# A change to a kernel

A Trainium2 kernel in raw Bass. Each change is traced through the code before it is run; then its result is given, and at the end why.

## The inputs

From the reference program:

~~~python
kernel_name = 'mk_rec_standalone_d1_rec_r8_2739f8'
_drawn_inputs = setup_inputs
def setup_inputs(seed: int=0):
    np.random.seed(seed)
    _w = jnp.asarray
    def _rec_inputs():
        import jax
        import jax.numpy as jnp
        _rk = jax.random.key(seed)
        r_diag_idx = jax.random.randint(jax.random.fold_in(_rk, 1), (2048, 32, 8), 0, 12500, jnp.int32)
        r_proc_idx = jax.random.randint(jax.random.fold_in(_rk, 2), (2048, 32, 8), 0, 12500, jnp.int32)
        return (r_diag_idx, r_proc_idx)
    r_diag_idx, r_proc_idx = _rec_inputs()
    def _L0_rec_setup():
        import jax, jax.numpy as jnp
        import numpy as np
        def _pool(embedding, idx):
            e = embedding[idx]
            return e.mean(axis=2).sum(axis=1)
        def _lstm(x, W_ih, W_hh, b_ih, b_hh):
            H = W_hh.shape[1]
            gx = x @ W_ih.T + (b_ih + b_hh)
            def step(carry, gx_t):
                h, c = carry
                gates = gx_t + h @ W_hh.T
                i, f, g, o = jnp.split(gates, 4)
                i, f, o = (jax.nn.sigmoid(i), jax.nn.sigmoid(f), jax.nn.sigmoid(o))
                g = jnp.tanh(g)
                c = f * c + i * g
                h = o * jnp.tanh(c)
                return ((h, c), h)
            h0 = jnp.zeros((H,), x.dtype)
            c0 = jnp.zeros((H,), x.dtype)
            _, hs = jax.lax.scan(step, (h0, c0), gx)
            return hs
        key = jax.random.key(seed)
        ks = jax.random.split(key, 12)
        T, A, B = (1024, 32, 8)
        V, D = (12500, 128)
        H1, H2, C = (512, 256, 100)
        s = 0.05
        return {'diag_idx': jax.random.randint(ks[0], (T, A, B), 0, V), 'proc_idx': jax.random.randint(ks[1], (T, A, B), 0, V), 'embedding': jax.random.normal(ks[2], (V, D), jnp.float32) * s, 'W_ih': jax.random.normal(ks[3], (4 * H1, 2 * D), jnp.float32) * s, 'W_hh': jax.random.normal(ks[4], (4 * H1, H1), jnp.float32) * s, 'b_ih': jax.random.normal(ks[5], (4 * H1,), jnp.float32) * s, 'b_hh': jax.random.normal(ks[6], (4 * H1,), jnp.float32) * s, 'W1': jax.random.normal(ks[7], (H2, H1), jnp.float32) * s, 'b1': jax.random.normal(ks[8], (H2,), jnp.float32) * s, 'W_out': jax.random.normal(ks[9], (C, H2), jnp.float32) * s, 'b_out': jax.random.normal(ks[10], (C,), jnp.float32) * s}
    _L0_rec_all = _L0_rec_setup()
    _L0_rec_in = {k: v for k, v in _L0_rec_all.items() if k in ('embedding', 'W_ih', 'W_hh', 'b_ih', 'b_hh', 'W1', 'b1', 'W_out', 'b_out')}
    del _L0_rec_all
    return {'r_diag_idx': r_diag_idx, 'r_proc_idx': r_proc_idx, 'L0_rec_embedding': _L0_rec_in['embedding'], 'L0_rec_W_ih': _L0_rec_in['W_ih'], 'L0_rec_W_hh': _L0_rec_in['W_hh'], 'L0_rec_b_ih': _L0_rec_in['b_ih'], 'L0_rec_b_hh': _L0_rec_in['b_hh'], 'L0_rec_W1': _L0_rec_in['W1'], 'L0_rec_b1': _L0_rec_in['b1'], 'L0_rec_W_out': _L0_rec_in['W_out'], 'L0_rec_b_out': _L0_rec_in['b_out']}
def setup_inputs(seed=0):
    import zlib
    import numpy as np
    out = dict(_drawn_inputs(seed))
    spreads = {}
    factors = {}
    for name, (base, spread) in spreads.items():
        noise = np.random.default_rng([zlib.crc32(name.encode()), seed]).standard_normal(out[name].shape)
        drawn = base * np.exp(spread * noise) if base else spread * noise
        out[name] = jnp.asarray(drawn.astype(out[name].dtype))
    for name, factor in factors.items():
        out[name] = (out[name] * factor).astype(out[name].dtype)
    return out
~~~

## The kernel

This version passes the check below. Parts that the changes do not touch are left out, as marked.

~~~python
from contextlib import ExitStack
import concourse.bass as bass
from concourse import mybir
ALU = mybir.AluOpType
ACT = mybir.ActivationFunctionType
AX = mybir.AxisListType
F32 = mybir.dt.float32
BF16 = mybir.dt.bfloat16
I32 = mybir.dt.int32
I16 = mybir.dt.int16
P = 128
T = 2048
V, D = 12500, 128
POOLED = 256
MEAN_OVER = 8
HALVES = POOLED // P
ROWS = 2 * T
LO = 128
# ... lines 19 to 28 stand in the diff
STAGED = 4
H = 512
G4 = 4 * H
KH = H // P
NJ = H // P
CH = 32
L = T // CH
WARM = 52
# ... lines 37 to 42 stand in the diff
    with ctx:
        def sb(name, shape, dt):
            return ctx.enter_context(nc.sbuf_tensor(name, shape, dt))
        def sem(name):
            return ctx.enter_context(nc.semaphore(name))
# ... lines 48 to 55 stand in the diff
        ramp = sb("ramp", [P, LO], I16)
        ramp32 = counts[:, 0:2 * LO].bitcast(I32)
        ident = sb("ident", [P, P], F32)
        shift = sb("shift", [P, P], F32)
# ... lines 60 to 65 stand in the diff
        def tpart(n, k):
            return tparts_v[:, k * THI:(k + 1) * THI, n, :]
        def cnt(buf):
            return counts[:, buf * HI * BLOCK:(buf + 1) * HI * BLOCK].rearrange("p (h r) -> p h r", r=BLOCK)
        UC = UNIT * HALVES
        def lo_codes(buf):
            at = buf * UC * CODE
            return codes[:, at:at + UC * LO].rearrange("p (c v) -> p c v", v=LO)
        def hi_codes(buf):
            at = buf * UC * CODE + UC * LO
            return codes[:, at:at + UC * HI].rearrange("p (c v) -> p c v", v=HI)
        SW = THI * D
        late_stage = counts[:, HI * BLOCK:HI * BLOCK + 2 * (TCHUNKS - STAGED) * SW].bitcast(F32)
        def stage(k):
            if k < STAGED:
                return whh[:, k * SW:(k + 1) * SW]
# ... lines 82 to 91 stand in the diff
        taken = [0]
# ... lines 93 to 106 stand in the diff
        agree_row = carve(1)
        redo = carve(1).bitcast(I32)
        w1_sb = carve(KH * H2).rearrange("p (k n) -> p k n", k=KH)
        wo_sb = carve(2 * C).rearrange("p (k n) -> p k n", k=2)
        b1_sb = carve(2)
        bo_sb = carve(C)
        h1 = [carve(2 * 512).rearrange("p (m n) -> p m n", m=2) for _ in range(2)]
        out_sb = carve(T // P * C).rearrange("p (n c) -> p n c", c=C)
# ... lines 115 to 133 stand in the diff
        rest1_done, rest2_done = sem("rest1_done"), sem("rest2_done")
        ones_set, ident_set, shift_set, biassel_set = (sem(x) for x in ("ones_set", "ident_set", "shift_set",
                                                                         "biassel_set"))
        ramp_ready = sem("ramp_ready")
        blank = sem("blank")
        whh_in, wih_in, bias_in, head_in = sem("whh_in"), sem("wih_in"), sem("bias_in"), sem("head_in")
# ... lines 140 to 146 stand in the diff
        compare = sem("compare")
        compare_step = sem("compare_step")
# ... lines 149 to 151 left out
        h1_full = sem("h1_full")
        h1_ready = sem("h1_ready")
# ... lines 154 to 163 stand in the diff
                self.o = sem(name + "_o")
                self.terms = sem(name + "_terms")
                self.c = sem(name + "_c")
                self.h = sem(name + "_h")
# ... lines 168 to 176 stand in the diff
        block = ctx.enter_context(nc.Block())
        @block.sync
        def _(sp):
            def load_raw(b, buf):
                sp.dma_start(raw[:, buf, :], raw_idx[b]).then_inc(raw_in[buf], 16)
            load_raw(0, 0)
            load_raw(1, 1)
            full = table[0:(HI - 1) * LO, :].rearrange("(h l) d -> l h d", l=LO)
            for k in range(TCHUNKS):
                if k < TCHUNKS - 1:
                    sp.dma_start(stage(k).rearrange("p (h d) -> p h d", d=D),
                                 full[:, k * THI:(k + 1) * THI, :]).then_inc(table_in[k], 16)
                else:
                    sp.dma_start(stage(k)[:, 0:(THI - 1) * D].rearrange("p (h d) -> p h d", d=D),
                                 full[:, k * THI:HI - 1, :]).then_inc(table_in[k], 16)
# ... lines 192 to 209 stand in the diff
            sp.dma_start(b1_sb, b1).then_inc(head_in, 16)
            sp.dma_start(bo_sb[0:1, :], b_out).then_inc(head_in, 16)
            out_v = out.rearrange("(n p) c -> p n c", p=P)
            for n in range(4):
                sp.wait_ge(y_out, 4 * n + 4)
                sp.dma_start(out_v[:, 4 * n:4 * n + 4, :], out_sb[:, 4 * n:4 * n + 4, :]).then_inc(stored, 16)
            sp.wait_ge(stored, 16 * 4)
# ... lines 217 to 238 stand in the diff
                        pe.wait_ge(low_done, hi // THI + 1)
                    mm = nc.tensor.matmul(ps[:, X_BANK + par, 0:3 * D], c[:, hi, :], parts(hi),
                                          start=(hi == 0), stop=(hi == HI - 1))
                if u == of - 1:
                    mm.then_inc(x_full, 1)
            def turn(b, par):
# ... lines 245 to 343 stand in the diff
            def hidden(n):
                for m in range(2):
# ... lines 346 to 348 left out
                    for k in range(KH):
                        mm = nc.tensor.matmul(ps[:, q % 4, :], w1_sb[:, k, m * P:(m + 1) * P],
                                              hs_flat[:, k, 512 * n:512 * n + 512],
                                              start=(k == 0), stop=(k == KH - 1))
                    mm.then_inc(h1_full, 1)
            def head(n):
                pe.wait_ge(h1_ready, 2 * n + 2)
                for t in range(4):
# ... lines 357 to 361 left out
                    for m in range(2):
                        mm = nc.tensor.matmul(o, h1[n % 2][:, m, P * t:P * t + P], wo_sb[:, m, :],
                                              start=False, stop=(m == 1))
                    mm.then_inc(y_full, 1)
# ... lines 366 to 371 left out
        def _(act):
            def split(step):
                if step < TCHUNKS:
                    act.wait_ge(table_in[step], 32 if step == TCHUNKS - 1 else 16)
                    nc.scalar.activation(tpart(0, step), stage_v(step), ACT.Copy).then_inc(top_done, 1)
                if 0 <= step - 1 < TCHUNKS:
                    act.wait_ge(rest1_done, step)
                    nc.scalar.activation(tpart(1, step - 1), stage_v(step - 1), ACT.Copy).then_inc(mid_done, 1)
# ... lines 380 to 431 stand in the diff
                with redo_needed(act, 1):
                    with act.Fori(1, CH - 1) as n:
                        run(again, n * L)
                act.nop()
            act.wait_ge(head_in, 64)
            for n in range(4):
                if n >= 2:
                    act.wait_ge(y_full, 4 * (n - 1))
                for m in range(2):
                    q = 2 * n + m
                    act.wait_ge(h1_full, q + 1)
                    nc.scalar.activation(h1[n % 2][:, m, :], ps[:, q % 4, :], ACT.Relu,
                                         bias=b1_sb[:, m:m + 1]).then_inc(h1_ready, 1)
        @block.vector
        def _(dve):
            nc.vector.memset(biassel[:, :], 0.0).then_inc(biassel_zero, 1)
            dve.wait_ge(biassel_zero, 1)
            for q in range(3):
                last = nc.vector.memset(biassel[32 * q:32 * q + 2, :], 1.0)
            last.then_inc(biassel_set, 1)
# ... lines 452 to 454 left out
            def decode(b, buf):
                dve.wait_ge(raw_in[buf], 16 * b + 16)
                low16 = raw[:, buf, :].bitcast(I16).rearrange("p (c e) -> p c e", e=2)[:, :, 0:1]\
                    .to_broadcast([P, BLOCK * HALVES, 2])
                nc.vector.tensor_scalar(lo2[:, :, :], low16, LO - 1, None, ALU.bitwise_and).then_inc(decoded, 1)
                nc.vector.tensor_scalar(hi2[:, :, :], low16, 7, None, ALU.logical_shift_right).then_inc(decoded, 1)
            def one_hot(codes_v, n, pairs, u):
# ... lines 462 to 522 stand in the diff
                nc.vector.tensor_copy(start, ps[:, S_BANK, 0:2 * P]).then_inc(done, 1)
            def vote(n):
                dve.wait_ge(seam2, n + 1)
                nc.vector.tensor_tensor(diff, ps[:, S_BANK, 0:2 * P], start, ALU.subtract).then_inc(compare_step, 1)
                dve.wait_ge(compare_step, 3 * n + 1)
                nc.vector.tensor_tensor(sq, diff, diff, ALU.mult).then_inc(compare_step, 1)
                dve.wait_ge(compare_step, 3 * n + 2)
                nc.vector.tensor_scalar(agree, sq, TOL * TOL, None, ALU.is_le).then_inc(compare_step, 1)
# ... lines 531 to 541 stand in the diff
            with redo_needed(dve, 0):
                dve.wait_ge(main.kept, L + 2)
# ... lines 544 to 546 left out
                with redo_needed(dve, 1):
                    with dve.Fori(1, CH - 1) as n:
                        dve.wait_ge(again.kept, n * L + 2)
# ... lines 550 to 553 left out
            for y in range(T // P):
                dve.wait_ge(y_full, y + 1)
                nc.vector.tensor_copy(out_sb[:, y, :], ps[:, 4 + y % 2, 0:C]).then_inc(y_out, 1)
        @block.gpsimd
        def _(pool):
            nc.gpsimd.iota(ramp32, pattern=[[1, LO]], base=0, channel_multiplier=0).then_inc(ramp_ready, 1)
            nc.gpsimd.memset(stage(TCHUNKS - 1)[:, (THI - 1) * D:THI * D], 0.0).then_inc(tail_zero, 1)
# ... lines 561 to 564 left out
            nc.gpsimd.affine_select(out=ident[:, :], in_=ident[:, :], compare_op=ALU.not_equal, fill=1.0,
                                    base=0, pattern=[[-1, P]], channel_multiplier=1).then_inc(ident_set, 1)
            nc.gpsimd.affine_select(out=shift[:, :], in_=shift[:, :], compare_op=ALU.not_equal, fill=1.0,
                                    base=1, pattern=[[-1, P]], channel_multiplier=1).then_inc(blank, 1)
            pool.wait_ge(blank, 3)
            nc.gpsimd.memset(shift[:, :].rearrange("p (j c) -> p j c", c=CH)[:, :, 0:1], 0.0).then_inc(shift_set, 1)
            def rest(n, k, wait, done):
                pool.wait_ge(wait, k + 1)
                nc.gpsimd.tensor_tensor(stage_v(k), stage_v(k), tpart(n, k), ALU.subtract).then_inc(done, 1)
# ... lines 574 to 578 left out
            def sum_parts(b, par):
                pool.wait_ge(x_out, b + 1)
                top, mid, low = (xparts[:, par, n * D:(n + 1) * D] for n in range(3))
                nc.gpsimd.tensor_tensor(mid, mid, low, ALU.add).then_inc(x_half, 1)
                pool.wait_ge(x_half, b + 1)
                nc.gpsimd.tensor_tensor(top, top, mid, ALU.add).then_inc(x_summed, 1)
# ... lines 585 to 594 stand in the diff
                                          hT[1 - par].rearrange("p (k c) -> p k c", k=KH).unsqueeze(3))\
                        .then_inc(r.kept, 1)
            def keep_last(r, l, par):
                if r.keep:
                    h = hT[1 - par].rearrange("p (k c) -> p k c", k=KH).unsqueeze(3)
# ... lines 600 to 618 stand in the diff
                run(again, 0)
                with redo_needed(pool, 1):
                    with pool.Fori(1, CH - 1) as n:
                        run(again, n * L)
                pool.nop()
def kernel(r_diag_idx, r_proc_idx, L0_rec_embedding, L0_rec_W_ih, L0_rec_W_hh, L0_rec_b_ih, L0_rec_b_hh,
           L0_rec_W1, L0_rec_b1, L0_rec_W_out, L0_rec_b_out):
    import numpy as np
    import concourse.bacc as bacc
# ... lines 628 to 634 stand in the diff
    def tall(w):
        n = w.shape[0]
        return w.reshape(n, -1, P).transpose(2, 1, 0).reshape(P, -1)
# ... lines 638 to 657 left out
~~~

## The check

Each version is built for the chip and then run in the instruction-level simulator with its race detector on. The run must end, and the outputs must be finite and agree with the reference within bounds. A version can fail by a data race, a semaphore race, a deadlock, NaN or inf, wrong values, a read of memory that it has not written, or a refusal by the build. The simulator fills memory that was never written with NaN and refuses most reads of bytes that still belong to an earlier tile.

## Change 1, to the kernel above

~~~diff
--- before.py
+++ after.py
@@ -19,10 +19,8 @@
 HI = -(-V // LO)
 BLOCK = 128
 BLOCKS = ROWS // BLOCK
-UNIT = 16
+UNIT = 8
 UNITS = BLOCK // UNIT
-GROUP = 8
-GROUPS = BLOCK // GROUP
 CODE = LO + HI
 TCHUNKS = 7
 THI = HI // TCHUNKS
@@ -37,6 +35,9 @@
 TOL = 2.0 ** -19
 H2 = 256
 C = 100
+FIRST = L - WARM
+WARM_BLOCKS = WARM // 2
+HALF = UNITS // 2
 GIF, OUTG = (0, 0, 384), (1, 384, 128)
 def lstm_kernel(nc, raw_idx, table, w_ih, w_hh, b_ih, b_hh, w1, b1, w_out, b_out, out):
     ctx = ExitStack()
@@ -48,8 +49,9 @@
         tparts = sb("tparts", [P, 3 * HI * D], BF16)
         counts = sb("counts", [P, 2 * HI * BLOCK], BF16)
         codes = sb("codes", [P, 2 * UNIT * HALVES * CODE], BF16)
-        xT = sb("xT", [P, ROWS], F32)
         whh = sb("whh", [P, KH * G4], F32)
+        wih_sb = sb("wih", [P, 2 * G4], F32)
+        bias3 = sb("bias3", [P, G4], BF16)
         raw = sb("raw", [P, 2, BLOCK * HALVES], I32)
         lo2 = sb("lo2", [P, BLOCK * HALVES, 2], I16)
         hi2 = sb("hi2", [P, BLOCK * HALVES, 2], I16)
@@ -60,6 +62,8 @@
         biassel = sb("biassel", [P, CH], BF16)
         ones = sb("ones", [P, P], F32)
         xparts = sb("xparts", [P, 2, 3 * D], F32)
+        xT_new = sb("xT_new", [P, 2, BLOCK], F32)
+        xT_old = sb("xT_old", [P, 2, BLOCK], F32)
         tparts_v = tparts[:, :].rearrange("p (h n d) -> p h n d", n=3, d=D)
         def parts(hi):
             return tparts[:, hi * 3 * D:(hi + 1) * 3 * D]
@@ -82,10 +86,8 @@
             return late_stage[:, (k - STAGED) * SW:(k - STAGED + 1) * SW]
         def stage_v(k):
             return stage(k).rearrange("p (h d) -> p h d", d=D)
-        late = codes[:, :].bitcast(F32)
-        wih = late[:, 0:2 * G4].rearrange("p (k n) -> p k n", k=2)
-        bias = late[:, 2 * G4:3 * G4]
-        bias3 = codes[:, 6 * G4:7 * G4]
+        bias = whh[:, 0:G4]
+        wih = wih_sb[:, :].rearrange("p (k n) -> p k n", k=2)
         hs = counts[:, 0:2 * KH * T].bitcast(F32).rearrange("p (k c l) -> p k c l", k=KH, c=CH)
         hs_flat = counts[:, 0:2 * KH * T].bitcast(F32).rearrange("p (k t) -> p k t", k=KH)
         rest = tparts[:, :].bitcast(F32)
@@ -93,14 +95,15 @@
         def carve(n):
             taken[0] += n
             return rest[:, taken[0] - n:taken[0]]
-        gc = carve(2 * P)
-        sig_if = carve(2 * P)
-        products = carve(2 * P)
+        def tile(name, n):
+            return sb(name, [P, n], F32)[:, :]
+        gc = tile("gc", 2 * P)
+        sig_if = tile("sig_if", 2 * P)
+        products = tile("products", 2 * P)
         tanh_g, c_now = gc[:, 0:P], gc[:, P:2 * P]
-        sig_o, tanh_c, h_now = (carve(P) for _ in range(3))
-        hT = [carve(P) for _ in range(2)]
-        xs = [carve(2 * CH).rearrange("p (s c) -> p s c", s=2) for _ in range(2)]
-        start = carve(2 * P)
+        sig_o, tanh_c, h_now = (tile(name, P) for name in ("sig_o", "tanh_c", "h_now"))
+        hT = [tile(f"hT{i}", P) for i in range(2)]
+        start = tile("start", 2 * P)
         diff = carve(2 * P)
         sq = carve(2 * P)
         agree = carve(2 * P)
@@ -115,19 +118,28 @@
         whh_v = whh[:, :].rearrange("p (k n) -> p k n", k=KH)
         ps = ctx.enter_context(nc.psum_tensor("ps", [P, 8, 512], F32))
         X_BANK = 4
-        XT_BANK = 6
-        T_BANK, S_BANK = 6, 7
+        T_BANK = 6
+        S_BANK = 7
+        def xT_ps(par):
+            return ps[:, T_BANK, par * BLOCK:(par + 1) * BLOCK]
+        hT_ps = ps[:, T_BANK, 2 * P:3 * P]
+        def early(par):
+            return lambda rows, s: ps[rows, S_BANK, 0:3 * P] if s == 0 else ps[rows, X_BANK + par, 3 * P:4 * P]
+        def later(par):
+            return lambda rows, s: ps[rows, 2 * par + s, 0:(3 * P if s == 0 else P)]
+        EVERY = slice(0, P)
         raw_in = [sem(f"raw_in{i}") for i in range(2)]
         decoded = sem("decoded")
         codes_ready = sem("codes_ready")
-        group_full = sem("group_full")
-        group_out = sem("group_out")
+        counts_full = sem("counts_full")
+        counts_out = sem("counts_out")
         x_full = sem("x_full")
         x_out = sem("x_out")
         x_half = sem("x_half")
         x_summed = sem("x_summed")
         xT_full = sem("xT_full")
         xT_out = sem("xT_out")
+        xT_kept = [sem(f"xT_kept{i}") for i in range(2)]
         table_in = [sem(f"table_in{k}") for k in range(TCHUNKS)]
         tail_zero = sem("tail_zero")
         top_done, mid_done, low_done = sem("top_done"), sem("mid_done"), sem("low_done")
@@ -140,7 +152,7 @@
         bias_zero = sem("bias_zero")
         biassel_zero = sem("biassel_zero")
         bias_split = sem("bias_split")
-        zero_state = sem("zero_state")
+        warm_c_zero = sem("warm_c_zero")
         seam1 = sem("seam1")
         seam1_set = sem("seam1_set")
         seam2 = sem("seam2")
@@ -154,10 +166,11 @@
         y_full = sem("y_full")
         y_out = sem("y_out")
         stored = sem("stored")
+        x_dram = nc.dram_tensor("x_dram", (BLOCKS, P, BLOCK), F32, kind="Internal").ap()
         class Run:
-            def __init__(self, name, first, steps, keep):
-                self.first, self.steps, self.keep = first, steps, keep
-                self.xs_ready = sem(name + "_xs_ready")
+            def __init__(self, name, keep):
+                self.keep = keep
+                self.x_in = [sem(f"{name}_x_in{i}") for i in range(2)]
                 self.full = [sem(f"{name}_full{s}") for s in range(2)]
                 self.gif = sem(name + "_gif")
                 self.tc = sem(name + "_tc")
@@ -168,9 +181,9 @@
                 self.turned = sem(name + "_turned")
                 self.hT = sem(name + "_hT")
                 self.kept = sem(name + "_kept")
-        warm = Run("warm", L - WARM, WARM, False)
-        main = Run("main", 0, L, True)
-        again = Run("again", 0, L, True)
+        warm = Run("warm", False)
+        main = Run("main", True)
+        again = Run("again", True)
         def redo_needed(eng, n):
             eng.wait_ge(redo_set, n + 1)
             return eng.If(eng.value_load(redo[0:1, 0:1], min_val=0, max_val=1) > 0)
@@ -192,18 +205,48 @@
                     sp.wait_ge(tail_zero, 1)
                     sp.dma_start(stage(k)[0:V - (HI - 1) * LO, (THI - 1) * D:THI * D],
                                  table[(HI - 1) * LO:V, :]).then_inc(table_in[k], 16)
-            with sp.Fori(0, BLOCKS // 2 - 1) as i:
-                for buf in range(2):
-                    sp.wait_ge(decoded, i * 4 + 2 * buf + 2)
-                    load_raw(2 * i + buf + 2, buf)
-            sp.wait_ge(low_done, TCHUNKS)
-            sp.dma_start(whh[:, :], w_hh).then_inc(whh_in, 16)
-            sp.wait_ge(group_full, BLOCKS * GROUPS)
-            sp.dma_start(late[:, 0:2 * G4], w_ih).then_inc(wih_in, 16)
+            sp.dma_start(wih_sb[:, :], w_ih).then_inc(wih_in, 16)
             sp.wait_ge(bias_zero, 1)
             for q in range(3):
                 sp.dma_start(bias[32 * q:32 * q + 1, :], b_ih).then_inc(bias_in, 16)
                 sp.dma_start(bias[32 * q + 1:32 * q + 2, :], b_hh).then_inc(bias_in, 16)
+            def next_raw(b, buf):
+                sp.wait_ge(decoded, 2 * b + 2)
+                load_raw(b + 2, buf)
+            def keep_x(b, par, slot):
+                sp.wait_ge(xT_out, b + 1)
+                sp.dma_start(x_dram[slot], xT_new[:, par, :]).then_inc(xT_kept[par], 16)
+            for b in range(3):
+                next_raw(b, b % 2)
+                if b == 2:
+                    sp.wait_ge(bias_split, 5)
+                    sp.dma_start(whh[:, :], w_hh).then_inc(whh_in, 16)
+                    keep_x(0, 0, FIRST // 2)
+            with sp.Fori(0, WARM_BLOCKS // 2 - 1) as i:
+                for e in range(2):
+                    next_raw(2 * i + e + 3, 1 - e)
+                    keep_x(2 * i + e + 1, 1 - e, 2 * i + e + 1 + FIRST // 2)
+            for b in range(WARM_BLOCKS + 1, BLOCKS + 2):
+                if b + 2 < BLOCKS:
+                    next_raw(b, b % 2)
+                keep_x(b - 2, b % 2, (b - 2 + FIRST // 2) % (BLOCKS))
+            def run(r, base):
+                for m in range(2):
+                    sp.dma_start(xT_old[:, m, :], x_dram[m]).then_inc(r.x_in[m], 16)
+                with sp.Fori(1, L // 4) as i:
+                    for m in range(2):
+                        sp.wait_ge(r.full[1], base + 4 * i + 2 * m - 2)
+                        sp.dma_start(xT_old[:, m, :], x_dram[2 * i + m]).then_inc(r.x_in[m], 16)
+            for par in range(2):
+                sp.wait_ge(xT_kept[par], 16 * (BLOCKS // 2))
+            run(main, 0)
+            with redo_needed(sp, 0):
+                run(again, 0)
+                with redo_needed(sp, 1):
+                    with sp.Fori(1, CH - 1) as n:
+                        sp.wait_ge(again.full[1], n * L)
+                        run(again, n * L)
+                sp.nop()
             sp.wait_ge(x_full, BLOCKS)
             sp.dma_start(w1_sb, w1.rearrange("p (k n) -> p k n", k=KH)).then_inc(head_in, 16)
             sp.dma_start(wo_sb, w_out.rearrange("p (k n) -> p k n", k=2)).then_inc(head_in, 16)
@@ -217,22 +260,20 @@
         @block.tensor
         def _(pe):
             def histogram(b, u, first_block=False):
-                buf = u % 2
-                lo, hi = lo_codes(buf), hi_codes(buf)
+                lo, hi = lo_codes(u % 2), hi_codes(u % 2)
                 pe.wait_ge(codes_ready, b * UNITS + u + 1)
-                for g in range(UNIT // GROUP):
-                    if not (first_block and u == 0):
-                        pe.wait_ge(group_out, b * GROUPS + 2 * u + g - 1)
-                    for r in range(GROUP):
-                        at = HI * (r % 4)
-                        for half in range(HALVES):
-                            col = (g * GROUP + r) * HALVES + half
-                            mm = nc.tensor.matmul(ps[:, 2 * g + r // 4, at:at + HI], lo[:, col, :], hi[:, col, :],
-                                                  start=(half == 0), stop=(half == HALVES - 1))
-                    mm.then_inc(group_full, 1)
+                if not (first_block and u < 2):
+                    pe.wait_ge(counts_out, b * UNITS + u - 1)
+                for r in range(UNIT):
+                    at = HI * (r % 4)
+                    for half in range(HALVES):
+                        col = r * HALVES + half
+                        mm = nc.tensor.matmul(ps[:, 2 * (u % 2) + r // 4, at:at + HI], lo[:, col, :], hi[:, col, :],
+                                              start=(half == 0), stop=(half == HALVES - 1))
+                mm.then_inc(counts_full, 1)
             def pool_slice(b, par, u, of, table_waits=False):
                 if u == 0:
-                    pe.wait_ge(group_out, b * GROUPS + GROUPS)
+                    pe.wait_ge(counts_out, b * UNITS + UNITS)
                 c = cnt(par)
                 for hi in range(HI * u // of, HI * (u + 1) // of):
                     if table_waits and (hi % THI == 0 or hi == HI * u // of):
@@ -245,99 +286,132 @@
                 pe.wait_ge(x_summed, b + 1)
                 nc.tensor.transpose(ps[:, XT_BANK, par * BLOCK:(par + 1) * BLOCK], xparts[:, par, 0:D],
                                     ident[:, :]).then_inc(xT_full, 1)
-            for u in range(UNITS):
-                histogram(0, u, first_block=True)
-            pe.wait_ge(ident_set, 1)
-            for u in range(UNITS):
-                histogram(1, u)
-                pool_slice(0, 0, u, UNITS, table_waits=True)
-            with pe.Fori(0, BLOCKS // 2 - 1) as i:
-                for par in range(2):
-                    for u in range(UNITS):
-                        histogram(2 * i + par + 2, u)
-                        pool_slice(2 * i + par + 1, 1 - par, u, UNITS)
-                        if u == 2:
-                            turn(2 * i + par, par)
-            pool_slice(BLOCKS - 1, 1, 0, 2)
-            turn(BLOCKS - 2, 0)
-            pool_slice(BLOCKS - 1, 1, 1, 2)
-            turn(BLOCKS - 1, 1)
             def quad(j):
                 return slice(CH * j, CH * j + CH)
-            def bias_part(par, seg):
+            def bias_part(place, seg):
                 s, c0, n = seg
                 for j in range(NJ):
-                    nc.tensor.matmul(ps[quad(j), 2 * par + s, 0:n], biassel[:, :],
+                    nc.tensor.matmul(place(quad(j), s), biassel[:, :],
                                      bias3[:, j * 512 + c0:j * 512 + c0 + n], start=True, stop=False)
-            def x_part(par, seg):
+            def x_part(place, seg, x, ks=(0, 1)):
                 s, c0, n = seg
-                for k in range(2):
+                for k in ks:
                     for j in range(NJ):
-                        nc.tensor.matmul(ps[quad(j), 2 * par + s, 0:n], xs[par][:, k, :],
+                        nc.tensor.matmul(place(quad(j), s), x[:, CH * k:CH * k + CH],
                                          wih[:, k, j * 512 + c0:j * 512 + c0 + n], start=False, stop=False)
-            def h_part(r, par, seg):
+            def h_part(r, place, seg, par):
                 s, c0, n = seg
                 for k in range(KH):
                     for j in range(NJ):
-                        mm = nc.tensor.matmul(ps[quad(j), 2 * par + s, 0:n], hT[par][:, CH * k:CH * k + CH],
+                        mm = nc.tensor.matmul(place(quad(j), s), hT[par][:, CH * k:CH * k + CH],
                                               whh_v[:, k, j * 512 + c0:j * 512 + c0 + n],
                                               start=False, stop=(k == KH - 1))
                 mm.then_inc(r.full[s], 1)
-            def step(r, s, par, more):
-                h_part(r, par, GIF)
-                h_part(r, par, OUTG)
-                if more:
-                    bias_part(1 - par, OUTG)
-                    bias_part(1 - par, GIF)
-                    pe.wait_ge(r.xs_ready, s + 2)
-                    x_part(1 - par, OUTG)
+            def turn_h(r, s):
                 pe.wait_ge(r.h, s + 1)
-                nc.tensor.transpose(ps[:, T_BANK, 0:P], h_now, ident[:, :]).then_inc(r.turned, 1)
-                if more:
-                    x_part(1 - par, GIF)
+                nc.tensor.transpose(hT_ps, h_now, ident[:, :]).then_inc(r.turned, 1)
+            def turn_x(b, par):
+                pe.wait_ge(x_summed, b + 1)
+                nc.tensor.transpose(xT_ps(par), xparts[:, par, 0:D], ident[:, :]).then_inc(xT_full, 1)
+            def beside(u, b, par):
+                v, place = u % HALF, early(1 - par)
+                half = u // HALF
+                s = 2 * b + half
+                x = xT_new[:, par, half * 2 * CH:(half + 1) * 2 * CH]
+                if v == 1:
+                    pe.wait_ge(x_out, b + 2)
+                    bias_part(place, OUTG)
+                    bias_part(place, GIF)
+                    pe.wait_ge(xT_out, b + 1)
+                    x_part(place, OUTG, x)
+                    x_part(place, GIF, x)
+                if v == 2:
+                    pe.wait_ge(warm.hT, s + 1)
+                    h_part(warm, place, GIF, half)
+                if v == 3:
+                    h_part(warm, place, OUTG, half)
+                if v == 6:
+                    pe.wait_ge(xT_out, b + 2)
+                    turn_h(warm, s)
+            def body(b, par, table_waits=False, pool=True, turn=True, steps=True):
+                for u in range(UNITS):
+                    histogram(b, u, first_block=not pool)
+                    if pool:
+                        pool_slice(b - 1, 1 - par, u, UNITS, table_waits)
+                    if steps:
+                        beside(u, b - 3, 1 - par)
+                    if turn and u == 2:
+                        turn_x(b - 2, par)
+            body(0, 0, pool=False, turn=False, steps=False)
+            pe.wait_ge(ident_set, 1)
+            body(1, 1, table_waits=True, turn=False, steps=False)
+            body(2, 0, steps=False)
+            pe.wait_ge(wih_in, 16)
+            pe.wait_ge(whh_in, 16)
+            pe.wait_ge(bias_split, 5)
+            pe.wait_ge(biassel_set, 1)
+            with pe.Fori(0, WARM_BLOCKS // 2) as i:
+                for e in range(2):
+                    body(2 * i + e + 3, 1 - e)
+            for b in range(WARM_BLOCKS + 3, BLOCKS):
+                body(b, b % 2, steps=False)
+            pool_slice(BLOCKS - 1, 1, 0, 2)
+            turn_x(BLOCKS - 2, 0)
+            pool_slice(BLOCKS - 1, 1, 1, 2)
+            turn_x(BLOCKS - 1, 1)
+            def step(r, s, q, more):
+                par = q % 2
+                h_part(r, later(par), GIF, par)
+                h_part(r, later(par), OUTG, par)
+                if more is not None:
+                    place = later(1 - par)
+                    n = (q + 1) % 4
+                    x = xT_old[:, n // 2, n % 2 * 2 * CH:(n % 2 + 1) * 2 * CH]
+                    bias_part(place, OUTG)
+                    bias_part(place, GIF)
+                    if n % 2 == 0:
+                        pe.wait_ge(r.x_in[n // 2], more)
+                    x_part(place, OUTG, x)
+                    x_part(place, GIF, x, (0,))
+                turn_h(r, s)
+                if more is not None:
+                    x_part(place, GIF, x, (1,))
                     pe.wait_ge(r.hT, s + 1)
-            def run(r, base, begin):
-                bias_part(0, OUTG)
-                bias_part(0, GIF)
-                pe.wait_ge(r.xs_ready, base + 1)
-                x_part(0, OUTG)
-                x_part(0, GIF)
+            def run(r, base, turns, begin):
+                bias_part(later(0), OUTG)
+                bias_part(later(0), GIF)
+                pe.wait_ge(r.x_in[0], turns + 16)
+                x_part(later(0), OUTG, xT_old[:, 0, 0:2 * CH])
+                x_part(later(0), GIF, xT_old[:, 0, 0:2 * CH])
                 begin()
-                with pe.Fori(0, r.steps // 2 - 1) as i:
-                    for par in range(2):
-                        step(r, base + 2 * i + par, par, True)
-                for par in range(2):
-                    step(r, base + r.steps - 2 + par, par, par == 0)
+                with pe.Fori(0, L // 4 - 1) as i:
+                    for q in range(4):
+                        step(r, base + 4 * i + q, q, turns + 16 * i + (32 if q == 3 else 16))
+                for q in range(4):
+                    step(r, base + L - 4 + q, q, turns + 4 * L if q < 3 else None)
             def seam(done):
                 nc.tensor.matmul(ps[:, S_BANK, 0:P], shift[:, :], c_now, start=True, stop=True)
                 nc.tensor.matmul(ps[:, S_BANK, P:2 * P], h_now, shift[:, :], start=True, stop=True).then_inc(done, 1)
-            def begin_warm():
-                pe.wait_ge(zero_state, 2)
-                pe.wait_ge(whh_in, 16)
-            pe.wait_ge(wih_in, 16)
-            pe.wait_ge(bias_split, 5)
-            pe.wait_ge(biassel_set, 1)
             pe.wait_ge(shift_set, 1)
-            run(warm, 0, begin_warm)
             seam(seam1)
-            run(main, 0, lambda: pe.wait_ge(seam1_set, 1))
+            run(main, 0, 0, lambda: pe.wait_ge(seam1_set, 1))
             def vote(n):
                 seam(seam2)
                 pe.wait_ge(compare, n + 1)
-                nc.tensor.matmul(ps[0:1, T_BANK, 0:1], agree_row, ones[:, 0:1], start=True, stop=True)\
+                nc.tensor.matmul(ps[0:1, S_BANK, 2 * P:2 * P + 1], agree_row, ones[:, 0:1], start=True, stop=True)\
                     .then_inc(agree_sum, 1)
             vote(0)
             pe.wait_ge(main.kept, L + 2)
             with redo_needed(pe, 0):
                 pe.wait_ge(restarted, 1)
-                run(again, 0, lambda: None)
+                run(again, 0, 0, lambda: None)
                 vote(1)
                 pe.wait_ge(again.kept, L + 2)
                 with redo_needed(pe, 1):
                     with pe.Fori(1, CH - 1) as n:
                         seam(seam2)
                         pe.wait_ge(restarted, n + 1)
-                        run(again, n * L, lambda: None)
+                        run(again, n * L, n * 4 * L, lambda: None)
                     pe.wait_ge(again.kept, (CH - 1) * L + 2)
                 pe.nop()
             pe.wait_ge(head_in, 64)
@@ -380,52 +454,72 @@
                 if 0 <= step - 2 < TCHUNKS:
                     act.wait_ge(rest2_done, step - 1)
                     nc.scalar.activation(tpart(2, step - 2), stage_v(step - 2), ACT.Copy).then_inc(low_done, 1)
-            def counts_out(b, par, g):
-                act.wait_ge(group_full, b * GROUPS + g + 1)
+            def take_counts(b, par, g):
+                act.wait_ge(counts_full, b * UNITS + g + 1)
                 at = ps[:, 2 * (g % 2):2 * (g % 2) + 2, 0:4 * HI].rearrange("p b (r h) -> p h b r", h=HI)
-                nc.scalar.activation(cnt(par)[:, :, g * GROUP:(g + 1) * GROUP].rearrange("p h (b r) -> p h b r", b=2),
-                                     at, ACT.Copy).then_inc(group_out, 1)
+                nc.scalar.activation(cnt(par)[:, :, g * UNIT:(g + 1) * UNIT].rearrange("p h (b r) -> p h b r", b=2),
+                                     at, ACT.Copy).then_inc(counts_out, 1)
             def x_rows_out(b, par):
                 act.wait_ge(x_full, b + 1)
                 nc.scalar.activation(xparts[:, par, :], ps[:, X_BANK + par, 0:3 * D], ACT.Copy,
                                      scale=1.0 / MEAN_OVER).then_inc(x_out, 1)
             def x_turned_out(b, par):
                 act.wait_ge(xT_full, b + 1)
-                nc.scalar.activation(xT[:, bass.ds(b * BLOCK, BLOCK)], ps[:, XT_BANK, par * BLOCK:(par + 1) * BLOCK],
-                                     ACT.Copy).then_inc(xT_out, 1)
+                nc.scalar.activation(xT_new[:, par, :], xT_ps(par), ACT.Copy).then_inc(xT_out, 1)
+            def act_gif(r, s, place):
+                act.wait_ge(r.full[0], s + 1)
+                nc.scalar.activation(sig_if, place(EVERY, 0)[:, P:3 * P], ACT.Sigmoid)
+                nc.scalar.activation(tanh_g, place(EVERY, 0)[:, 0:P], ACT.Tanh).then_inc(r.gif, 1)
+            def act_o(r, s, place):
+                act.wait_ge(r.full[1], s + 1)
+                nc.scalar.activation(sig_o, place(EVERY, 1), ACT.Sigmoid).then_inc(r.o, 1)
+            def act_c(r, s):
+                act.wait_ge(r.c, s + 1)
+                nc.scalar.activation(tanh_c, c_now, ACT.Tanh).then_inc(r.tc, 1)
+            def body(b, par, turn=True, steps=True, stored=None, parts=False):
+                if turn:
+                    x_rows_out(b - 2, par)
+                for u in range(UNITS):
+                    if parts and u % 2 == 0:
+                        split(u // 2)
+                    take_counts(b, par, u)
+                    if turn and u == 3:
+                        if stored is not None:
+                            act.wait_ge(xT_kept[par], stored)
+                        x_turned_out(b - 2, par)
+                    if steps:
+                        s = 2 * (b - 3) + u // HALF
+                        if u % HALF == 2:
+                            act_gif(warm, s, early(par))
+                        if u % HALF == 3:
+                            act_o(warm, s, early(par))
+                        if u % HALF == 4:
+                            act_c(warm, s)
             act.wait_ge(ones_set, 1)
             nc.scalar.activation(xparts[:, 0, 0:1], ones[:, 0:1], ACT.Sigmoid)
-            for g in range(GROUPS):
-                if g % 2 == 0:
-                    split(g // 2)
-                counts_out(0, 0, g)
-            split(UNITS)
+            body(0, 0, turn=False, steps=False, parts=True)
+            split(UNITS // 2)
             act.wait_ge(low_done, TCHUNKS)
-            for g in range(GROUPS):
-                counts_out(1, 1, g)
-            with act.Fori(0, BLOCKS // 2 - 1) as i:
-                for par in range(2):
-                    x_rows_out(2 * i + par, par)
-                    for g in range(GROUPS):
-                        counts_out(2 * i + par + 2, par, g)
-                        if g == 8:
-                            x_turned_out(2 * i + par, par)
+            body(1, 1, turn=False, steps=False)
+            body(2, 0, steps=False)
+            body(3, 1)
+            with act.Fori(0, WARM_BLOCKS // 2 - 1) as i:
+                for e in range(2):
+                    body(2 * i + e + 4, e, stored=16 * i + 16)
+            body(WARM_BLOCKS + 2, 0, stored=8 * WARM_BLOCKS)
+            for b in range(WARM_BLOCKS + 3, BLOCKS):
+                body(b, b % 2, steps=False, stored=16 * ((b - 2) // 2))
             for par in range(2):
                 x_rows_out(BLOCKS - 2 + par, par)
+                act.wait_ge(xT_kept[par], 16 * (BLOCKS // 2 - 1))
                 x_turned_out(BLOCKS - 2 + par, par)
-            def step(r, s, par):
-                act.wait_ge(r.full[0], s + 1)
-                nc.scalar.activation(sig_if, ps[:, 2 * par, P:3 * P], ACT.Sigmoid)
-                nc.scalar.activation(tanh_g, ps[:, 2 * par, 0:P], ACT.Tanh).then_inc(r.gif, 1)
-                act.wait_ge(r.full[1], s + 1)
-                nc.scalar.activation(sig_o, ps[:, 2 * par + 1, 0:P], ACT.Sigmoid).then_inc(r.o, 1)
-                act.wait_ge(r.c, s + 1)
-                nc.scalar.activation(tanh_c, c_now, ACT.Tanh).then_inc(r.tc, 1)
             def run(r, base):
-                with act.Fori(0, r.steps // 2) as i:
+                with act.Fori(0, L // 2) as i:
                     for par in range(2):
-                        step(r, base + 2 * i + par, par)
-            run(warm, 0)
+                        s = base + 2 * i + par
+                        act_gif(r, s, later(par))
+                        act_o(r, s, later(par))
+                        act_c(r, s)
             run(main, 0)
             with redo_needed(act, 0):
                 run(again, 0)
@@ -462,61 +556,77 @@
                 c = pairs[:, UC * u:UC * u + UC, :].unsqueeze(2).to_broadcast([P, UC, n // 2, 2])
                 r = ramp[:, 0:n].rearrange("p (v e) -> p v e", e=2).unsqueeze(1).to_broadcast([P, UC, n // 2, 2])
                 return nc.vector.tensor_tensor(codes_v.rearrange("p c (v e) -> p c v e", e=2), c, r, ALU.is_equal)
-            def code_block(pair, b, buf, first=False):
-                if not first:
-                    dve.wait_ge(codes_ready, b * UNITS)
-                decode(pair, buf)
-                dve.wait_ge(decoded, 2 * b + 2)
-                for u in range(UNITS):
-                    if not (first and u < 2):
-                        dve.wait_ge(group_full, b * GROUPS + 2 * (u - 1))
-                    one_hot(lo_codes(u % 2), LO, lo2, u)
-                    one_hot(hi_codes(u % 2), HI, hi2, u).then_inc(codes_ready, 1)
-            code_block(0, 0, 0, first=True)
-            code_block(0, 1, 1)
-            with dve.Fori(1, BLOCKS // 2) as i:
-                for buf in range(2):
-                    code_block(i, 2 * i + buf, buf)
-            dve.wait_ge(group_full, BLOCKS * GROUPS)
-            nc.vector.memset(bias3, 0.0)
-            nc.vector.memset(bias, 0.0).then_inc(bias_zero, 1)
-            dve.wait_ge(bias_in, 16 * 6)
-            dve.wait_ge(bias_zero, 1)
-            done = 0
-            for part_n in range(3):
-                for q in range(part_n, 3):
-                    rows = slice(32 * q, 32 * q + 32)
-                    last = nc.vector.tensor_copy(bias3[rows, :], bias[rows, :])
-                last.then_inc(bias_split, 1)
-                done += 1
-                if part_n < 2:
-                    dve.wait_ge(bias_split, done)
-                    for q in range(part_n + 1, 3):
-                        rows = slice(32 * q, 32 * q + 32)
-                        last = nc.vector.tensor_tensor(bias[rows, :], bias[rows, :], bias3[rows, :], ALU.subtract)
-                    last.then_inc(bias_split, 1)
-                    done += 1
-                    dve.wait_ge(bias_split, done)
-            dve.wait_ge(x_full, BLOCKS)
-            nc.vector.memset(hT[0], 0.0).then_inc(zero_state, 1)
-            nc.vector.memset(c_now, 0.0).then_inc(zero_state, 1)
-            dve.wait_ge(zero_state, 2)
-            def step(r, s, par):
+            def dve_c(r, s):
                 dve.wait_ge(r.gif, s + 1)
                 nc.vector.tensor_tensor(products, sig_if, gc, ALU.mult).then_inc(r.terms, 1)
                 dve.wait_ge(r.terms, s + 1)
                 nc.vector.tensor_tensor(c_now, products[:, 0:P], products[:, P:2 * P], ALU.add).then_inc(r.c, 1)
+            def dve_h(r, s):
                 dve.wait_ge(r.o, s + 1)
                 dve.wait_ge(r.tc, s + 1)
                 nc.vector.tensor_tensor(h_now, sig_o, tanh_c, ALU.mult).then_inc(r.h, 1)
+            def dve_hT(r, s, par):
                 if r.keep:
                     dve.wait_ge(r.kept, s + 1)
                 dve.wait_ge(r.turned, s + 1)
-                nc.vector.tensor_copy(hT[1 - par], ps[:, T_BANK, 0:P]).then_inc(r.hT, 1)
+                nc.vector.tensor_copy(hT[1 - par], hT_ps).then_inc(r.hT, 1)
+            def body(b, buf, turn, steps=True, first=False):
+                if not first:
+                    dve.wait_ge(codes_ready, b * UNITS)
+                decode(turn, buf)
+                dve.wait_ge(decoded, 2 * b + 2)
+                for u in range(UNITS):
+                    if not (first and u < 2):
+                        dve.wait_ge(counts_full, b * UNITS + u - 1)
+                    one_hot(lo_codes(u % 2), LO, lo2, u)
+                    one_hot(hi_codes(u % 2), HI, hi2, u).then_inc(codes_ready, 1)
+                    if steps:
+                        s = 2 * (b - 3) + u // HALF
+                        if u % HALF == 4:
+                            dve_c(warm, s)
+                        if u % HALF == 5:
+                            dve_h(warm, s)
+                        if u % HALF == 7:
+                            dve_hT(warm, s, u // HALF)
+            def split_biases():
+                dve.wait_ge(bias_in, 16 * 6)
+                done = 0
+                for part_n in range(3):
+                    for q in range(part_n, 3):
+                        rows = slice(32 * q, 32 * q + 32)
+                        last = nc.vector.tensor_copy(bias3[rows, :], bias[rows, :])
+                    last.then_inc(bias_split, 1)
+                    done += 1
+                    if part_n < 2:
+                        dve.wait_ge(bias_split, done)
+                        for q in range(part_n + 1, 3):
+                            rows = slice(32 * q, 32 * q + 32)
+                            last = nc.vector.tensor_tensor(bias[rows, :], bias[rows, :], bias3[rows, :], ALU.subtract)
+                        last.then_inc(bias_split, 1)
+                        done += 1
+                        dve.wait_ge(bias_split, done)
+            nc.vector.memset(hT[0], 0.0).then_inc(warm.hT, 1)
+            nc.vector.memset(c_now, 0.0).then_inc(warm_c_zero, 1)
+            nc.vector.memset(bias3[96:128, :], 0.0)
+            body(0, 0, 0, steps=False, first=True)
+            body(1, 1, 0, steps=False)
+            dve.wait_ge(low_done, TCHUNKS)
+            nc.vector.memset(bias, 0.0).then_inc(bias_zero, 1)
+            body(2, 0, 1, steps=False)
+            split_biases()
+            dve.wait_ge(warm_c_zero, 1)
+            with dve.Fori(0, WARM_BLOCKS // 2) as i:
+                for e in range(2):
+                    body(2 * i + e + 3, 1 - e, i + 1 + e)
+            for b in range(WARM_BLOCKS + 3, BLOCKS):
+                body(b, b % 2, b // 2, steps=False)
             def run(r, base):
-                with dve.Fori(0, r.steps // 2) as i:
+                with dve.Fori(0, L // 2) as i:
                     for par in range(2):
-                        step(r, base + 2 * i + par, par)
+                        s = base + 2 * i + par
+                        dve_c(r, s)
+                        dve_h(r, s)
+                        dve_hT(r, s, par)
             def from_seam(done):
                 nc.vector.tensor_copy(c_now, ps[:, S_BANK, 0:P])
                 nc.vector.tensor_copy(hT[0], ps[:, S_BANK, P:2 * P])
@@ -531,11 +641,10 @@
                 dve.wait_ge(compare_step, 3 * n + 3)
                 nc.vector.tensor_reduce(agree_row, agree, AX.X, ALU.add).then_inc(compare, 1)
                 dve.wait_ge(agree_sum, n + 1)
-                nc.vector.tensor_scalar(redo[0:1, :], ps[0:1, T_BANK, 0:1], float(2 * P * P), None, ALU.is_lt)\
+                nc.vector.tensor_scalar(redo[0:1, :], ps[0:1, S_BANK, 2 * P:2 * P + 1], float(2 * P * P), None, ALU.is_lt)\
                     .then_inc(redo_set, 1)
-            run(warm, 0)
             dve.wait_ge(seam1, 1)
-            dve.wait_ge(warm.hT, WARM)
+            dve.wait_ge(warm.hT, WARM + 1)
             from_seam(seam1_set)
             run(main, 0)
             vote(0)
@@ -585,10 +694,6 @@
             with pool.Fori(0, BLOCKS // 2) as i:
                 for par in range(2):
                     sum_parts(2 * i + par, par)
-            x_v = xT[:, :].rearrange("p (s c l) -> p s c l", s=2, c=CH)
-            def fetch(r, l, par):
-                nc.gpsimd.tensor_copy(xs[par].unsqueeze(3), x_v[:, :, :, bass.ds(l + r.first, 1)])\
-                    .then_inc(r.xs_ready, 1)
             def keep(r, l, par):
                 if r.keep:
                     nc.gpsimd.tensor_copy(hs[:, :, :, bass.ds(l, 1)],
@@ -600,19 +705,14 @@
                     one = ones[:, :].rearrange("p (k c) -> p k c", k=KH).unsqueeze(3)
                     nc.gpsimd.tensor_tensor(hs[:, :, :, l:l + 1], h, one, ALU.mult).then_inc(r.kept, 1)
             def run(r, base):
-                for par in range(2):
-                    fetch(r, par, par)
-                with pool.Fori(0, r.steps // 2 - 1) as i:
+                with pool.Fori(0, L // 2 - 1) as i:
                     for par in range(2):
                         pool.wait_ge(r.hT, base + 2 * i + par + 1)
-                        fetch(r, 2 * i + par + 2, par)
                         keep(r, 2 * i + par, par)
                 for par in range(2):
-                    pool.wait_ge(r.hT, base + r.steps - 1 + par)
-                    keep_last(r, r.steps - 2 + par, par)
-            pool.wait_ge(xT_out, BLOCKS)
+                    pool.wait_ge(r.hT, base + L - 1 + par)
+                    keep_last(r, L - 2 + par, par)
             pool.sem_inc(main.kept, 2)
-            run(warm, 0)
             run(main, 0)
             with redo_needed(pool, 0):
                 pool.sem_inc(again.kept, 2)
@@ -628,7 +728,8 @@
     from concourse.bass_utils import run_bass_kernel_spmd
     def a(x):
         return np.asarray(x)
-    idx = np.stack([a(r_diag_idx), a(r_proc_idx)]).reshape(BLOCKS, BLOCK, HALVES, P).transpose(0, 3, 1, 2)
+    idx = np.stack([a(r_diag_idx), a(r_proc_idx)]).reshape(2, CH, BLOCKS, 2, HALVES, P)
+    idx = np.roll(idx.transpose(2, 5, 3, 0, 1, 4), -(FIRST // 2), axis=0)
     order = [2, 0, 1, 3]
     def gates(w):
         return w.reshape(4, NJ, P, -1)[order].transpose(1, 0, 2, 3).reshape(G4, -1)
~~~

### Trace

1. The hunks in order.
- Constants: `UNIT` becomes 8, so `UNITS`=16. `GROUP` goes; `FIRST`=12, `WARM_BLOCKS`=26 and `HALF`=8 arrive.
- Buffers: `xT` goes; `wih_sb`, `bias3`, `xT_new`, `xT_old` and the state tiles get their own SBUF; `bias` moves into `whh`.
- PSUM: bank 6 holds `xT_ps` and `hT_ps`. Banks 4, 5 and 7 hold the early gates.
- Semaphores: `counts_full`, `counts_out`, `xT_kept`, `x_in` and `warm_c_zero` are new.
- SP: stores x to `x_dram`, reloads it, and joins the redo branches.
- PE, ACT, DVE: the 52 warm steps are woven into blocks 3 to 28.
- Pool: `fetch` and the warm run go. Host: index order is rolled by 6.

2. Space. HI=98 and CODE=226, so `codes` falls from 28928 to 14464 bytes and `xT` frees 16384. Added: 16384+4096+1024+1024+6656=29184. Freed: 30848. Net growth is negative, so the passing layout is not exceeded.

3. Are staging and biases safe in `whh`? Four stages take 7168 of 8192 floats, and `bias` lies over stages 0 and 1. DVE does `dve.wait_ge(low_done, TCHUNKS)` before `memset(bias...)`, the six row DMAs follow `bias_zero`, and `whh` is loaded after `bias_split` 5, the last read of `bias`. `bias3` rows 0–95 come from the first copies and rows 96–127 from the memset. Every byte has a writer before PE passes `bias_split` 5.

4. Does the start-up deadlock? SP stands at `bias_zero` before loading block 2. DVE reaches that memset after bodies 0 and 1, which need only blocks 0 and 1, loaded first. ACT runs `split(0..7)` within body 0 and `split(8)` after; nine steps cover TCHUNKS+2. DVE body 2 then gets raw 2 through `next_raw(0,0)`. SP at b=2 waits for `bias_split`, which needs DVE body 2, whose input is already issued. It proceeds.

5. Block arithmetic. SP's loop i=0..11 does next_raw 3..26 and keep_x 1..24; the tail b=27..33 does keep_x 25..31 and loads 29..31. The slot is (b+6)%32, matching `np.roll(..., -6)`. PE and DVE run steps for bodies 3..28; ACT for 3, then 4..27, then 28. All give s=0..51. The DVE turn argument `i+1+e` is 1 for block 3, 2 for block 4 and 14 for block 28, equal to b//2.

6. Is `xT_new` overwritten early? ACT body 4 waits `xT_kept[0]` 16 and body 5 waits `xT_kept[1]` 16. Body 28 asks 208=13·16 after even blocks 0..24; body 29 asks 13·16; the last two ask 240. Counts agree, and since each store waits for the previous one on its parity, no two DMAs share a semaphore in flight. PE's own reads of the old block precede the `turn_x` that ACT waits for.

7. Early gates in bank 4+parity(b). Body b pools block b-1 into the other bank. PE waits `x_out` ≥ b-1, so block b-2's rows have left before `start=True` clears the bits. Could body b+1's pooling hit ACT's read of the second gate? `pool_slice` at u=0 waits `counts_out` 16b+16, and ACT issues `act_o` at u=11 before unit 15; ACT is strict FIFO. Bank 7 reuse at u=9 follows `counts_out` 16b+8, past ACT's u=2 and u=3; at the next body's u=1 it follows 16b+16. No two groups are open in one bank and quadrant.

8. Bank 6 has three users, so a bank collision is the main suspicion. The Trainium skill's PSUM page states that two engines in one bank and quadrant collide even at disjoint columns. `turn_h` waits `xT_out` b-1, so ACT's copy of block b-2 is over. `turn_x` at u=2 stands after `beside`, where v=2 waits `warm.hT` s+1, so DVE's read of the previous hT is over. Body 29 has no `beside`; there `histogram(29,2)` waits `codes_ready` from DVE instructions queued after the last `dve_hT`. At the tail, `turn_x(31)` waits `x_summed` 32, which needs `x_rows_out(31)`, queued on ACT after `x_turned_out(30)`. Each pair has an order.

9. The woven wait cycle, s in body b: PE v=2 fills gif, ACT u=2 reads, DVE u=4 forms c, ACT u=4 takes tanh, DVE u=5 makes h, PE u=6 turns, DVE u=7 copies. DVE emits the codes of its unit before each wait, so PE can reach u=6; ACT's u=3 needs PE's u=2 only. ACT's u=10 needs hT from DVE u=7. No cycle. s=0 finds `warm.hT`=1 from the memset, and DVE's final wait is 53.

10. Histograms: unit u uses banks 2(u%2) and its neighbour, waiting `counts_out` u-1 cumulative; code buffers wait `counts_full` u-1. Both leave exactly two units in flight. `cnt(1)` over the late stages is written only after ACT's `low_done` wait.

11. The main run. SP waits both `xT_kept` at 256, all 16 stores each, before reading `x_dram`. The reload of `xT_old[0]` at trip i waits `full[1]` 4i-2, so step 4i-3's x matmuls are done; m=1 waits 4i. PE asks `x_in[1]` 16i+16 at q=1 and `x_in[0]` 16i+32 at q=3; the last asks reach 256=4L. For `again`, turns are n·256 and base n·64; SP first waits `full[1]` n·L.

12. Removed waits. Pool no longer waits `xT_out`, but its first `keep` follows `main.hT`, downstream of all pooling, so `hs` over `counts` is free. DVE's `x_full` wait is replaced by `seam1`, issued after the last pooling; `diff` over `tparts` is safe. `kept`≥s+1 still means keep s-2 is done.

13. The redo vote moves to bank 7 column 256. PE waits `compare`, after DVE's read of that bank, and DVE waits `agree_sum`. SP reads `redo` after `redo_set`; vote 1 needs SP's reloads, so it cannot overwrite it early. The restart lines on DVE are partly left out and are not judged.

14. Host order: axes become block, P, half, s, chunk, HALVES, so columns are half·64+s·32+c, which `x[:, CH*k:...]` expects. The final reshape is left out.

15. Nothing found. The riskiest new access is the shared use of bank 6, closed by `pe.wait_ge(xT_out, b + 2)` and by the `warm.hT` wait ahead of `turn_x`. The forecast is a pass, with residual risk in the unseen lines.

Verdict before the run: it passes the check (chance of passing: 84 in 100).

### Result

The version passed the check.

## Why change 1 passed

A near version failed with a data race:

~~~text
PsumBankConflict: PSUM bank conflict (core 0): PE WRITE(ps) and the earlier Activation READ(ps) both use PSUM bank 5, partitions 0-31, and nothing orders them: the earlier instruction is Activation instruction #73 and engine PE is only synchronized with Activation instructions through #72.
Prior Instruction I-5609 : ACT Activation wait:S[x_full]>=2 out=[dt.float32@xparts_set+384:[[768, 128], [1, 384]]] in=[dt.float32@ps_set+2560:[[4096, 128], [1, 384]], 0, 0.125, 0] func=ActivationFunctionType.Copy  update:S[x_out]++1
[cut]
~~~

From that version to this one:

~~~diff
--- before.py
+++ after.py
@@ -319,5 +319,6 @@
                 s = 2 * b + half
                 x = xT_new[:, par, half * 2 * CH:(half + 1) * 2 * CH]
-                if v == 0:
+                if v == 1:
+                    pe.wait_ge(x_out, b + 2)
                     bias_part(place, OUTG)
                     bias_part(place, GIF)
@@ -331,4 +332,5 @@
                     h_part(warm, place, OUTG, half)
                 if v == 6:
+                    pe.wait_ge(xT_out, b + 2)
                     turn_h(warm, s)
             def body(b, par, table_waits=False, pool=True, turn=True, steps=True):
@@ -337,8 +339,8 @@
                     if pool:
                         pool_slice(b - 1, 1 - par, u, UNITS, table_waits)
-                    if turn and u == 3:
-                        turn_x(b - 2, par)
                     if steps:
                         beside(u, b - 3, 1 - par)
+                    if turn and u == 2:
+                        turn_x(b - 2, par)
             body(0, 0, pool=False, turn=False, steps=False)
             pe.wait_ge(ident_set, 1)
@@ -482,5 +484,5 @@
                         split(u // 2)
                     take_counts(b, par, u)
-                    if turn and u == 5:
+                    if turn and u == 3:
                         if stored is not None:
                             act.wait_ge(xT_kept[par], stored)
~~~

In body 3, `x_rows_out(1, 1)` has ACT read bank 5, columns 0 to 383, while the early gates of step 0 go to `early(1)`: bank 7 and columns 384 to 511 of bank 5. Disjoint columns do not help. The Trainium skill's PSUM page states that TensorE writing and ScalarE reading one bank and quadrant together collide. That page and the message give the rule.

The near version issued `bias_part(place, OUTG)` at `v == 0` with no wait on `x_out`. Its message names exactly that ACT read: `wait:S[x_full]>=2`, input at ps offset 2560 = bank 5, 384 columns, Activation instruction #73. PE was synchronized only through #72. The PE write is not printed by name; likely it is the first `biassel` matmul. The `x_summed` wait inside `turn_x` came only at `u == 3`, too late.

Here `pe.wait_ge(x_out, b + 2)` with b = 0 asks for 2, the increment of that same read. In later bodies it asks for the copy of block b + 1 in the same way. The next pooling into the bank waits for `counts_out`, which ACT raises after its gate reads.

On a chip. No chip run of this version is shown, and a pass in the simulator leaves that open.

The trace in hindsight. The forecast was right. Step 7 decided it: "PE waits `x_out` ≥ b-1" is the line whose absence raced, though step 15 ranked bank 6 as riskiest.

Step 9 is false at "ACT's u=3 needs PE's u=2 only". `act_o` at u=3 waits `full[1]`, raised by `h_part(warm, place, OUTG, half)` at PE v=3; only `x_turned_out` there rests on u=2. There is still no cycle: PE's unit 3 needs `counts_out` 16b+2, ACT's unit 1.

The remaining numbers recount, among them 29184 against 30848 bytes, 208 and 256. Step 13 left the restart lines and step 14 the final reshape unjudged. The pass settles the layout; whether the redo branch ran is not shown.

To carry over. When a change writes new matmul groups into spare columns of a PSUM bank that another engine drains, check that the first write is ordered after that drain, for example by a wait on its increment, since a different column range of the same bank and quadrant gives no protection.
